# A change to a kernel

A Trainium2 kernel in Tile for eight cores. Each change is traced through the code before it is run; then its result is given, and at the end why.

## The inputs

From the reference program:

~~~python
kernel_name = 'mk_seq_preln_d1_jaxref_r8_28afbf'
~~~

The reference program's inputs, by name, type and shape, before any split over the cores:

~~~text
L0_attn_x: bfloat16 [8, 1024, 128]
L0_attn_w_wave: bfloat16 [128, 24]
L0_attn_b_wave: bfloat16 [24]
L0_attn_w_query: bfloat16 [128, 128]
L0_attn_b_query: bfloat16 [128]
L0_attn_key_weight: bfloat16 [16]
L0_attn_w_se1: bfloat16 [128, 32]
L0_attn_b_se1: bfloat16 [32]
L0_attn_w_se2: bfloat16 [32, 128]
L0_attn_b_se2: bfloat16 [128]
L0_attn_w_out: bfloat16 [128, 128]
L0_ffn_shared_w1: bfloat16 [512, 128]
L0_ffn_shared_w2: bfloat16 [128, 512]
L0_ffn_experts_w1: bfloat16 [8, 512, 128]
L0_ffn_experts_w2: bfloat16 [8, 128, 512]
L0_ffn_gate_w: bfloat16 [8, 128]
~~~

## The kernel

This version passes the check below.

~~~python
import numpy as np
import ml_dtypes
import concourse.bass as bass
import concourse.tile as tile
from concourse import mybir
F32 = mybir.dt.float32
BF16 = mybir.dt.bfloat16
U16 = mybir.dt.uint16
I16 = mybir.dt.int16
OP = mybir.AluOpType
ACT = mybir.ActivationFunctionType
AX = mybir.AxisListType
NT = 8
NA = 17
NE = 8
DELTA = 2.0 ** -12
def input_shard_spec():
    return {"L0_attn_x": (("core_a", "core_b", "hbm"), None, None)}
def _consts():
    bf = ml_dtypes.bfloat16
    ident = np.eye(128, dtype=np.float32)
    center = ident - 1.0 / 128
    m = np.arange(128, dtype=np.float32)
    lk = np.zeros((128, 7, 2, 128), np.float32)
    for di in range(7):
        d = di - 3
        for ab in range(2):
            lk[0:6:2, di, ab, :] = m + ab
            lk[1:6:2, di, ab, :] = -1.0
            lk[6:9, di, ab, :] = 128.0 * d
            lk[9, di, ab, :] = -DELTA
            lk[10, di, ab, :] = 0.5 if ab == 0 else -0.5
    perm = ident.reshape(128, 8, 16).transpose(0, 2, 1).reshape(128, 128)
    cb = np.concatenate([ident, center, lk.reshape(128, -1), perm], axis=1).astype(bf)
    p = np.arange(128, dtype=np.float32)[:, None]
    t = np.arange(8, dtype=np.float32)[None, :]
    rep = lambda v: np.broadcast_to(np.asarray(v, np.float32)[None, :], (128, len(v)))
    cf = np.concatenate([
        p + 128 * t,
        p,
        rep(np.arange(-16, 17)),
        rep(np.arange(17)),
        rep(np.arange(8)),
        rep([-0.5]),
        rep(np.arange(17) - 100.0),
        (np.arange(128)[:, None] % 16 == np.arange(16)[None, :]),
        (np.arange(128)[:, None] // 16 == np.arange(8)[None, :]),
        rep([1e-5]),
    ], axis=1).astype(np.float32)
    return cb, cf
def kernel(tc, ins, outs):
    nc = tc.nc
    out = outs[0]
    x_d = ins["L0_attn_x"]
    cb_np, cf_np = _consts()
    cb_d = nc.inline_tensor(cb_np, name="cbf")
    cf_d = nc.inline_tensor(cf_np, name="cff")
    from contextlib import ExitStack
    with ExitStack() as st:
        const = st.enter_context(tc.sbuf_pool(name="const", bufs=1))
        work = st.enter_context(tc.sbuf_pool(name="work", bufs=1))
        rot = st.enter_context(tc.sbuf_pool(name="rot", bufs=2))
        ps_v = st.enter_context(tc.psum_pool(name="ps_v", bufs=2))
        ps_o = st.enter_context(tc.psum_pool(name="ps_o", bufs=1))
        ps_h = st.enter_context(tc.psum_pool(name="ps_h", bufs=4))
        ps_y = st.enter_context(tc.psum_pool(name="ps_y", bufs=1))
        xs = const.tile([128, NT, 128], BF16, name="xs")
        x_v = x_d[0].rearrange("(t p) d -> p t d", p=128)
        cb1 = const.tile([128, 256], BF16, name="cb1")
        nc.sync.dma_start(out=xs[:, 0:4, :], in_=x_v[:, 0:4, :])
        nc.scalar.dma_start(out=cb1[:], in_=cb_d[:, 0:256])
        nc.sync.dma_start(out=xs[:, 4:8, :], in_=x_v[:, 4:8, :])
        wcat = const.tile([128, 152], BF16, name="wcat")
        nc.scalar.dma_start(out=wcat[:, 24:152], in_=ins["L0_attn_w_query"][:, :])
        nc.gpsimd.dma_start(out=wcat[:, 0:24], in_=ins["L0_attn_w_wave"][:, :])
        bcat = const.tile([128, 40], BF16, name="bcat")
        nc.gpsimd.dma_start(out=bcat[:, 0:24], in_=ins["L0_attn_b_wave"][:].partition_broadcast(128))
        NCF = cf_np.shape[1]
        cf = const.tile([128, NCF], F32, name="cf")
        nc.sync.dma_start(out=cf[:], in_=cf_d[:, :])
        cb2 = const.tile([128, 7 * 2 * 128], BF16, name="cb2")
        nc.vector.memset(cb2[:], 0.0)
        nc.sync.dma_start(out=cb2[0:12], in_=cb_d[0:12, 256:256 + 7 * 2 * 128])
        bq = const.tile([128, 1], BF16, name="bq")
        nc.sync.dma_start(out=bq[:], in_=ins["L0_attn_b_query"][:].unsqueeze(1))
        nc.sync.dma_start(out=bcat[:, 24:40], in_=ins["L0_attn_key_weight"][:].partition_broadcast(128))
        ident = cb1[:, 0:128]
        center = cb1[:, 128:256]
        lk = cb2[:].rearrange("k (d a m) -> k d a m", d=7, a=2)
        l_idx = cf[:, 0:8]
        l_loc = cf[:, 8:9]
        sgrid = cf[:, 9:42]
        agrid = cf[:, 42:59]
        eidx = cf[:, 59:67]
        nhalf = cf[:, 67:68]
        agm = cf[:, 68:85]
        kmask = cf[:, 85:101]
        hmask = cf[:, 101:109]
        won = const.tile([128, 161], BF16, name="won")
        wo = const.tile([128, 161], BF16, name="wo")
        wse2n = const.tile([32, 128], BF16, name="wse2n")
        wse2 = const.tile([32, 128], BF16, name="wse2")
        bse1 = const.tile([32, 1], BF16, name="bse1")
        perm = const.tile([128, 128], BF16, name="perm")
        nc.sync.dma_start(out=won[:, 0:32], in_=ins["L0_attn_w_se1"][:, :])
        nc.sync.dma_start(out=won[:, 32:160], in_=ins["L0_attn_w_out"][:, :])
        nc.sync.dma_start(out=won[:, 160:161], in_=ins["L0_attn_b_se2"][:].unsqueeze(1))
        nc.sync.dma_start(out=wse2n[:], in_=ins["L0_attn_w_se2"][:, :])
        nc.sync.dma_start(out=bse1[:], in_=ins["L0_attn_b_se1"][:].unsqueeze(1))
        nc.sync.dma_start(out=perm[:], in_=cb_d[:, 2048:2176])
        wse1 = wo[:, 0:32]
        wout = wo[:, 32:160]
        gw = const.tile([8, 128], BF16, name="gw")
        nc.sync.dma_start(out=gw[:], in_=ins["L0_ffn_gate_w"][:, :])
        xr = const.tile([128, 2, 4, 128], BF16, name="xr")
        nc.sync.dma_start(out=xr[:], in_=x_d[0].rearrange("(g p i) d -> p g i d", g=2, i=4))
        w1T = const.tile([128, 36, 128], BF16, name="w1T")
        w2T = const.tile([128, 4, 1024], BF16, name="w2T")
        w2Ts = const.tile([128, 4, 128], BF16, name="w2Ts")
        def load_experts(after):
            for dst, src in ((w1T[:, 32:36, :].rearrange("p c h -> p (c h)").unsqueeze(1), ins["L0_ffn_shared_w1"][:, :]),
                             (w2Ts[:], ins["L0_ffn_shared_w2"][:, :]),
                             (w1T[:, 0:32, :].rearrange("p c h -> p (c h)").unsqueeze(1), ins["L0_ffn_experts_w1"].rearrange("e h d -> (e h) d")),
                             (w2T[:], ins["L0_ffn_experts_w2"].rearrange("e d h -> (e d) h"))):
                dma = nc.sync.dma_start_transpose(out=dst, in_=src)
                tc.add_manual_dep(dma.ins, after.ins.name, mybir.DependencyInfo(mybir.DependencyClass.NoSync, mybir.DependencyReason.DATA),
                                  reason="after the handshake")
        bcf = const.tile([128, 24], F32, name="bcf")
        bqf = const.tile([128, 1], F32, name="bqf")
        keys = const.tile([128, 8], F32, name="keys")
        kcol = const.tile([128, 17], F32, name="kcol")
        bsef = const.tile([128, 2], F32, name="bsef")
        HB = []
        for a in range(NA):
            w = 1 if a < 8 else (2 if a < 16 else 3)
            L = 128 * (2 * w + 1)
            zpad = (L - 160 - 32 * a) // 2
            bufs = []
            for i in range(1):
                h = const.tile([128, 2, L], BF16, name=f"H{a}_{i}")
                if zpad > 0:
                    nc.gpsimd.memset(h[:, :, 0:zpad], 0.0)
                    nc.gpsimd.memset(h[:, :, L - zpad:L], 0.0)
                bufs.append(h)
            HB.append((bufs, w, zpad))
        PC = {}
        def codes(P, js=(0, 1)):
            dmax = 3 if P < 3 else 1
            dmin = -3 if P > 0 else -1
            if P not in PC:
                c0 = 112 if dmax == 3 else (3 - dmax) * 128
                c1 = 784 if dmin == -3 else (3 - dmin) * 128 + 128
                PC[P] = (rot.tile([128, 2, 2, 896], I16, name="AB", bufs=2), rot.tile([128, 2, 896], BF16, name="C", bufs=2),
                         rot.tile([128, 2, 160], BF16, name="C0", bufs=2), c0, c1)
            AB = PC[P][0]
            for j in js:
                for ab in range(2):
                    parts = [[d for d in (3, 2, 1, 0) if d <= dmax], [d for d in (-1, -2, -3) if d >= dmin]]
                    for dl in parts:
                        pu = ps_h.tile([128, 512], F32, name="pu", tag="h")
                        o = 0
                        first = None
                        for d in dl:
                            l0, l1 = (112, 128) if d == 3 else ((0, 16) if d == -3 else (0, 128))
                            if first is None:
                                first = (3 - d) * 128 + l0
                            nc.tensor.matmul(pu[:, o:o + l1 - l0], lk[:, d + 3, ab, :], rows[:, 2 * P + j, l0:l1], start=True, stop=True)
                            o += l1 - l0
                        nc.scalar.copy(AB[:, j, ab, first:first + o], pu[:, 0:o])
        def products(P):
            AB, C, C0, c0, c1 = PC[P]
            nc.vector.tensor_tensor(out=C[:, :, c0:c1], in0=AB[:, :, 0, c0:c1], in1=AB[:, :, 1, c0:c1], op=OP.mult)
            nc.vector.tensor_tensor(out=C0[:], in0=AB[:, :, 0, 368:528], in1=AB[:, :, 1, 368:528], op=OP.add)
        def hits(P, a):
            _, C, C0, c0, c1 = PC[P]
            bufs, w, zpad = HB[a]
            H = bufs[0]
            b0 = (3 - w) * 128
            lo = max(b0 + zpad, c0)
            hi = min(b0 + zpad + 160 + 32 * a, c1)
            eng = nc.gpsimd if (P, a) == (0, 16) else nc.vector
            if a == 0:
                nc.vector.tensor_scalar(out=H[:, :, 368 - b0:528 - b0], in0=C0[:], scalar1=0.0, scalar2=None, op0=OP.is_equal)
            else:
                eng.tensor_scalar(out=H[:, :, lo - b0:hi - b0], in0=C[:, :, lo:hi], scalar1=float(a * a), scalar2=None, op0=OP.is_equal)
        px = ps_h.tile([128, NT, 128], BF16, name="px", tag="h")
        xT = const.tile([128, NT, 128], BF16, name="xT")
        warm = const.tile([128, 2], F32, name="warm")
        whi = const.tile([128, 152], BF16, name="whi")
        wlo = const.tile([128, 152], BF16, name="wlo")
        stats = work.tile([128, NT, 6], F32, name="stats")
        mv = work.tile([128, NT, 2], F32, name="mv")
        rstd = work.tile([128, NT], F32, name="rstd")
        xn = const.tile([128, NT, 128], BF16, name="xn")
        xnv = xn[:].rearrange("p t (d h) -> p t d h", h=8)
        rhl = work.tile([128, 2, NT], BF16, name="rhl")
        rb = work.tile([128, NT * 128], F32, name="rb")
        zT = work.tile([128, NT * 128], F32, name="zT")
        SW = [128, NT, 24]
        zw_ = work.tile(SW, F32, name="zw_")
        th = work.tile([128, NT, 3, 8], F32, name="th")
        s3 = work.tile([128, NT, 3], F32, name="s3")
        fr = work.tile([128, NT], F32, name="fr")
        lp = work.tile([128, NT], F32, name="lp")
        lpg = work.tile([128, NT], F32, name="lpg")
        dec = work.tile([128, NT], F32, name="dec")
        rd = work.tile([128, NT], F32, name="rd")
        rq = work.tile([128, NT, 2], F32, name="rq")
        sp = work.tile([128, NT, 12], BF16, name="sp")
        r1 = work.tile([128, NT, 2], F32, name="r1")
        r2 = work.tile([128, NT, 2], F32, name="r2")
        rows = work.tile([128, NT, 128], BF16, name="rows")
        def transpose_x(hh):
            for i in range(4 * hh, 4 * hh + 4):
                nc.tensor.transpose(px[:, i, :], xs[:, i, :], ident)
            nc.scalar.copy(xT[:, 4 * hh:4 * hh + 4, :], px[:, 4 * hh:4 * hh + 4, :])
        def normalize(tiles, eng):
            for i in tiles:
                eng.tensor_scalar(out=xnv[:, i], in0=xs[:, i, :].rearrange("p (h d) -> p d h", h=8), scalar1=mv[:, i, 0:1], scalar2=rstd[:, i:i + 1],
                                        op0=OP.subtract, op1=OP.mult)
        SH = [128, NT, 33]
        SA = [128, NT, NA]
        ST = [128, NT, 8, NA]
        SG = [128, NT, 8]
        pos = work.tile(SH, F32, name="pos")
        v1 = work.tile(SH, F32, name="v1")
        vld = work.tile(SH, F32, name="vld")
        enx = work.tile(SA, F32, name="enx")
        cnt = work.tile(SA, BF16, name="cnt")
        am = work.tile(SA, F32, name="am")
        am2 = work.tile(SA, F32, name="am2")
        ac = work.tile(SA, F32, name="ac")
        amx = work.tile([128, NT, 2], F32, name="amx")
        g = work.tile(SG, F32, name="g")
        mx = work.tile(SG, F32, name="mx")
        mx2 = work.tile(SG, F32, name="mx2")
        S4 = [128, 4, 8, NA]
        env = work.tile(SA, BF16, name="env")
        t = work.tile(ST, F32, name="t")
        e = work.tile(ST, BF16, name="e")
        ee = work.tile(ST, BF16, name="ee")
        ne = work.tile(ST, BF16, name="ne")
        wt = const.tile([128, NT, NA, 8], BF16, name="wt")
        zsum = work.tile(SG, F32, name="zsum")
        zw = work.tile(SG, F32, name="zw")
        def table_exp(hh):
            eng = nc.vector if hh == 0 else nc.gpsimd
            q4 = slice(4 * hh, 4 * hh + 4)
            eng.tensor_tensor(out=t[:, q4], in0=ac[:, q4].unsqueeze(2).to_broadcast(S4), in1=g[:, q4].unsqueeze(3).to_broadcast(S4), op=OP.mult)
            eng.tensor_tensor(out=t[:, q4], in0=t[:, q4], in1=mx[:, q4].unsqueeze(3).to_broadcast(S4), op=OP.subtract)
            nc.scalar.activation(e[:, q4], t[:, q4], ACT.Exp)
        def table_norm(hh):
            q4 = slice(4 * hh, 4 * hh + 4)
            nc.vector.tensor_tensor(out=ne[:, q4], in0=e[:, q4], in1=cnt[:, q4].unsqueeze(2).to_broadcast(S4), op=OP.mult)
            nc.vector.tensor_reduce(out=zsum[:, q4], in_=ne[:, q4], axis=AX.X, op=OP.add)
            nc.vector.tensor_tensor(out=ne[:, q4], in0=ne[:, q4], in1=env[:, q4].unsqueeze(2).to_broadcast(S4), op=OP.mult)
            nc.vector.tensor_reduce(out=zw[:, q4], in_=ne[:, q4], axis=AX.X, op=OP.add)
            nc.gpsimd.tensor_tensor(out=ee[:, q4], in0=e[:, q4], in1=env[:, q4].unsqueeze(2).to_broadcast(S4), op=OP.mult)
            nc.vector.scalar_tensor_tensor(out=zw[:, q4], in0=zsum[:, q4], scalar=1e-8, in1=zw[:, q4], op0=OP.mult, op1=OP.add)
            nc.vector.reciprocal(zw[:, q4], zw[:, q4])
            return nc.vector.tensor_tensor(out=wt[:, q4].rearrange("p t a h -> p t h a"), in0=ee[:, q4], in1=zw[:, q4].unsqueeze(3).to_broadcast(S4), op=OP.mult)
        order = {mybir.EngineType.PE, mybir.EngineType.Activation, mybir.EngineType.DVE, mybir.EngineType.Pool}
        with tc.manual_schedule(engines=order):
            nc.vector.memset(warm[:, 0:1], 0.0)
            nc.vector.memset(warm[:, 1:2], 1e-5)
            nc.vector.memset(rows[:], 0.0)
            eps = warm[:, 1:2]
            nc.gpsimd.tensor_copy(bcf[:], bcat[:, 0:24])
            nc.gpsimd.memset(sp[:, :, 10:12], 1.0)
            nc.scalar.activation(warm[:, 0:1], warm[:, 0:1], ACT.Sqrt)
            transpose_x(0)
            pc = ps_h.tile([128, 152], F32, name="pc", tag="h")
            nc.tensor.matmul(pc[:], center, wcat[:], start=True, stop=True)
            nc.scalar.copy(whi[:], pc[:])
            transpose_x(1)
            for i in range(NT):
                nc.vector.bn_stats(out=stats[:, i, :], in_=xs[:, i, :])
            for i in range(NT):
                nc.vector.bn_aggr(out=mv[:, i, :], in_=stats[:, i, :])
            nc.vector.tensor_tensor(out=wlo[:], in0=pc[:], in1=whi[:], op=OP.subtract)
            nc.scalar.activation(rstd[:], mv[:, :, 1], ACT.Sqrt, bias=eps)
            nc.vector.reciprocal(rstd[:], rstd[:])
            nc.vector.tensor_copy(rhl[:, 0], rstd[:])
            pzw = ps_y.tile([128, NT, 24], F32, name="pzw", tag="py")
            for i in range(NT):
                nc.tensor.matmul(pzw[:, i, :], xT[:, i, :], whi[:, 0:24], start=True, stop=False)
                nc.tensor.matmul(pzw[:, i, :], xT[:, i, :], wlo[:, 0:24], start=False, stop=True)
            nc.vector.tensor_tensor(out=zw_[:], in0=pzw[:], in1=rstd[:].unsqueeze(2).to_broadcast(SW), op=OP.mult)
            nc.vector.tensor_tensor(out=rhl[:, 1], in0=rstd[:], in1=rhl[:, 0], op=OP.subtract)
            nc.vector.tensor_tensor(out=zw_[:], in0=zw_[:], in1=bcf[:].unsqueeze(1).to_broadcast(SW), op=OP.add)
            nc.scalar.activation(zw_[:], zw_[:], ACT.Silu)
            zw4 = zw_[:].rearrange("p t (k h) -> p t k h", k=3)
            nc.scalar.activation(th[:, :, 0:3:2, :], zw4[:, :, 0:3:2, :], ACT.Tanh, scale=0.5)
            nc.scalar.activation(th[:, :, 1, :], zw4[:, :, 1, :], ACT.Tanh)
            nc.gpsimd.tensor_copy(bqf[:], bq[:])
            nc.gpsimd.tensor_tensor(out=kcol[:, 0:16], in0=bcat[:, 24:40], in1=kmask, op=OP.mult)
            nc.vector.tensor_reduce(out=kcol[:, 16:17], in_=kcol[:, 0:16], axis=AX.X, op=OP.add)
            normalize(range(0, 4), nc.vector)
            nc.vector.tensor_scalar(out=keys[:], in0=hmask, scalar1=kcol[:, 16:17], scalar2=None, op0=OP.mult)
            pzs = []
            for hh in range(2):
                prb = ps_h.tile([128, 512], F32, name="prb", tag="h")
                for i in range(4):
                    for k in range(2):
                        nc.tensor.matmul(prb[:, 128 * i:128 * i + 128], rhl[:, k, 4 * hh + i:4 * hh + i + 1].to_broadcast([128, 128]), ident,
                                         start=(k == 0), stop=(k == 1))
                nc.scalar.copy(rb[:, 512 * hh:512 * hh + 512], prb[:])
                pz = ps_v.tile([128, 512], F32, name="pz", tag="pv")
                xh = xT[:, 4 * hh:4 * hh + 4, :].rearrange("p t l -> p (t l)")
                nc.tensor.matmul(pz[:], whi[:, 24:152], xh, start=True, stop=False)
                nc.tensor.matmul(pz[:], wlo[:, 24:152], xh, start=False, stop=True)
                pzs.append(pz)
            nc.vector.tensor_reduce(out=s3[:], in_=th[:], axis=AX.X, op=OP.add)
            nc.vector.tensor_scalar(out=fr[:], in0=s3[:, :, 0], scalar1=7.5 / 8, scalar2=8.5, op0=OP.mult, op1=OP.add)
            nc.vector.tensor_scalar(out=lp[:], in0=s3[:, :, 1], scalar1=2.0, scalar2=l_loc, op0=OP.mult, op1=OP.add)
            nc.vector.reciprocal(rq[:, :, 0], fr[:])
            nc.vector.scalar_tensor_tensor(out=lpg[:], in0=s3[:, :, 1], scalar=2.0, in1=l_idx, op0=OP.mult, op1=OP.add)
            nc.vector.tensor_tensor(out=rq[:, :, 1], in0=lp[:], in1=rq[:, :, 0], op=OP.mult)
            nc.vector.tensor_scalar(out=dec[:], in0=s3[:, :, 2], scalar1=4.75 / 8, scalar2=5.25, op0=OP.mult, op1=OP.add)
            nc.vector.tensor_copy(sp[:, :, 0:2], rq[:])
            nc.vector.tensor_scalar(out=dec[:], in0=dec[:], scalar1=0.1, scalar2=None, op0=OP.max)
            nc.vector.tensor_tensor(out=r1[:], in0=rq[:], in1=sp[:, :, 0:2], op=OP.subtract)
            nc.vector.reciprocal(rd[:], dec[:])
            nc.vector.tensor_copy(sp[:, :, 2:4], r1[:])
            nc.vector.tensor_copy(sp[:, :, 6:10:3], sp[:, :, 0:1].to_broadcast([128, NT, 2]))
            nc.vector.tensor_tensor(out=r2[:], in0=r1[:], in1=sp[:, :, 2:4], op=OP.subtract)
            nc.vector.tensor_copy(sp[:, :, 7], r1[:, :, 0])
            nc.vector.tensor_copy(sp[:, :, 4:6], r2[:])
            nc.vector.tensor_copy(sp[:, :, 8], r2[:, :, 0])
            nc.vector.scalar_tensor_tensor(out=rd[:], in0=rd[:], scalar=-1.0, in1=fr[:], op0=OP.mult, op1=OP.mult)
            pr0 = ps_o.tile([12, 4, 128], BF16, name="pr0", tag="po")
            for i in range(2):
                nc.tensor.transpose(pr0[:, i, :], sp[:, i, :], ident)
            nc.gpsimd.tensor_tensor(out=pos[:], in0=sgrid.unsqueeze(1).to_broadcast(SH), in1=fr[:].unsqueeze(2).to_broadcast(SH), op=OP.mult)
            nc.gpsimd.tensor_tensor(out=pos[:], in0=pos[:], in1=lpg[:].unsqueeze(2).to_broadcast(SH), op=OP.add)
            nc.gpsimd.tensor_tensor(out=enx[:], in0=agrid.unsqueeze(1).to_broadcast(SA), in1=rd[:].unsqueeze(2).to_broadcast(SA), op=OP.mult)
            pz1 = work.tile([128, 512], F32, name="pz1s")
            nc.scalar.copy(pz1[:], pzs[1][:])
            nc.gpsimd.tensor_tensor(out=zT[:, 512:1024], in0=pz1[:], in1=rb[:, 512:1024], op=OP.mult)
            normalize(range(4, NT), nc.gpsimd)
            def query(hh):
                cs = slice(512 * hh, 512 * hh + 512)
                if hh == 0:
                    nc.vector.tensor_tensor(out=zT[:, cs], in0=pzs[hh][:], in1=rb[:, cs], op=OP.mult)
                nc.scalar.activation(zT[:, cs], zT[:, cs], ACT.Silu, bias=bqf[:])
            nc.scalar.copy(rows[0:12, 0:2, :], pr0[:, 0:2, :])
            query(0)
            codes(0)
            for i in range(2, 4):
                nc.tensor.transpose(pr0[:, i, :], sp[:, i, :], ident)
            query(1)
            nc.scalar.activation(env[:], enx[:], ACT.Exp)
            nc.scalar.copy(rows[0:12, 2:4, :], pr0[:, 2:4, :])
            def counts(hh):
                q4 = slice(4 * hh, 4 * hh + 4)
                A4 = [128, 4, NA]
                nc.vector.tensor_scalar(out=v1[:, q4], in0=pos[:, q4], scalar1=-DELTA, scalar2=None, op0=OP.is_ge)
                nc.vector.scalar_tensor_tensor(out=vld[:, q4], in0=pos[:, q4], scalar=1024.0 - DELTA, in1=v1[:, q4], op0=OP.is_lt, op1=OP.mult)
                nc.vector.tensor_copy(cnt[:, q4, 0:1], vld[:, q4, 16:17])
                nc.vector.tensor_tensor(out=cnt[:, q4, 1:17], in0=vld[:, q4, 17:33], in1=vld[:, q4, 0:16][:, :, ::-1], op=OP.add)
                for dst, val in ((am, agrid), (am2, agm)):
                    nc.vector.scalar_tensor_tensor(out=dst[:, q4], in0=cnt[:, q4], scalar=0.0, in1=val.unsqueeze(1).to_broadcast(A4), op0=OP.is_gt, op1=OP.mult)
                nc.vector.tensor_reduce(out=amx[:, q4, 0], in_=am2[:, q4], axis=AX.X, op=OP.min)
                nc.vector.tensor_reduce(out=amx[:, q4, 1], in_=am[:, q4], axis=AX.X, op=OP.max)
                nc.vector.tensor_scalar(out=amx[:, q4, 0], in0=amx[:, q4, 0], scalar1=100.0, scalar2=None, op0=OP.add)
                nc.vector.tensor_tensor(out=ac[:, q4], in0=agrid.unsqueeze(1).to_broadcast(A4), in1=amx[:, q4, 1:2].to_broadcast(A4), op=OP.min)
                nc.vector.tensor_tensor(out=ac[:, q4], in0=ac[:, q4], in1=amx[:, q4, 0:1].to_broadcast(A4), op=OP.max)
            counts(0)
            def scores(hh):
                q4 = slice(4 * hh, 4 * hh + 4)
                S3 = [128, 4, 8]
                pq = ps_y.tile(S3, F32, name="pq", tag="py")
                for i in range(4):
                    l0 = 512 * hh + 128 * i
                    nc.tensor.matmul(pq[:, i, :], zT[:, l0:l0 + 128], keys[:], start=True, stop=True)
                nc.vector.scalar_tensor_tensor(out=g[:, q4], in0=pq[:], scalar=0.25, in1=fr[:, q4].unsqueeze(2).to_broadcast(S3), op0=OP.mult, op1=OP.mult)
                nc.vector.tensor_tensor(out=mx[:, q4], in0=g[:, q4], in1=amx[:, q4, 0:1].to_broadcast(S3), op=OP.mult)
                nc.vector.tensor_tensor(out=mx2[:, q4], in0=g[:, q4], in1=amx[:, q4, 1:2].to_broadcast(S3), op=OP.mult)
                nc.vector.tensor_tensor(out=mx[:, q4], in0=mx[:, q4], in1=mx2[:, q4], op=OP.max)
            products(0)
            mark = nc.vector.tensor_copy(warm[:, 0:1], warm[:, 1:2])
            for a in range(4):
                hits(0, a)
            scores(0)
            table_exp(0)
            for a in range(4, 8):
                hits(0, a)
            codes(1)
            pr = ps_h.tile([12, 4, 128], BF16, name="pr", tag="h")
            for i in range(4):
                nc.tensor.transpose(pr[:, i, :], sp[:, i + 4, :], ident)
            nc.scalar.copy(rows[0:12, 4:8, :], pr[:])
            table_norm(0)
        load_experts(mark)
        gwT = const.tile([128, 8], BF16, name="gwT")
        def small_weights():
            pg = ps_h.tile([128, 8], BF16, name="pg", tag="h")
            nc.tensor.transpose(pg[:], gw[:], ident[0:8, 0:8])
            nc.scalar.copy(gwT[:], pg[:])
            pp = ps_h.tile([128, 161], F32, name="pp", tag="h")
            nc.tensor.matmul(pp[:], perm[:], won[:], start=True, stop=True)
            nc.scalar.copy(wo[:], pp[:])
            nc.scalar.activation(bsef[:, 1:2], wo[:, 160:161], ACT.Copy, scale=0.5)
        og = [const.tile([128, 4, 128], BF16, name=f"og{G}") for G in range(2)]
        steps = [(P, a0) for P in range(4) for a0 in range(0, NA, 4)]
        ahead = [2]
        def hits_until(n):
            while ahead[0] < min(n, len(steps)):
                P, a0 = steps[ahead[0]]
                for a in range(a0, min(a0 + 4, NA)):
                    hits(P, a)
                ahead[0] += 1
        gathered = {}
        weighted = {}
        PD = {}
        def pair(P, hooks={}):
            acc = [None, None]
            parts = [[], []]
            for a0 in range(0, NA, 4):
                na = min(4, NA - a0)
                if a0 == 0 and 0 < P < 3:
                    codes(P + 1)
                if a0 == 0 and P < 3:
                    products(P + 1)
                hits_until(steps.index((P, a0)) + 3)
                for j in range(2):
                    T = 2 * P + j
                    pv = ps_v.tile([128, 4, 128], F32, name="pv")
                    for a in range(a0, a0 + na):
                        bufs, w, zpad = HB[a]
                        H = bufs[0]
                        da = [d for d in range(-w, w + 1) if 0 <= T + d < NT]
                        for d in da:
                            mm = nc.tensor.matmul(pv[:, a - a0, :], H[:, j, (w - d) * 128:(w - d) * 128 + 128], xn[:, T + d, :],
                                             start=(d == da[0]), stop=(d == da[-1]))
                    pd = rot.tile([128, 4, 128], BF16, name="pd", bufs=10)
                    vs = rot.tile([128, 4, 128], BF16, name="vs", bufs=10)
                    nc.scalar.copy(vs[:, 0:na, :], pv[:, 0:na, :])
                    prod = nc.vector.tensor_tensor(out=pd[:, 0:na, :].rearrange("p a (d h) -> p a d h", h=8),
                                            in0=vs[:, 0:na, :].rearrange("p a (d h) -> p a d h", h=8),
                                            in1=wt[:, T, a0:a0 + na, :].unsqueeze(2).to_broadcast([128, na, 16, 8]), op=OP.mult)
                    if a0 == 0:
                        acc[j] = pd
                    elif a0 < 12 or (a0 == 12 and P >= 2):
                        prev, acc[j] = acc[j], rot.tile([128, 4, 128], BF16, name="ps", bufs=4)
                        nc.gpsimd.tensor_tensor(out=acc[j][:], in0=prev[:], in1=pd[:], op=OP.add)
                    elif P < 2:
                        parts[j] += [src[:, a, :] for src, n in (((acc[j], 4), (pd, 4)) if a0 == 12 else ((pd, 1),)) for a in range(n)]
                    else:
                        ph = rot.tile([128, 2, 128], BF16, name="phalf", bufs=4)
                        nc.gpsimd.tensor_tensor(out=ph[:], in0=acc[j][:, 0:2], in1=acc[j][:, 2:4], op=OP.add)
                        parts[j] = [ph[:, 0, :], ph[:, 1, :], pd[:, 0, :]]
                gathered[(P, a0)], weighted[(P, a0)] = mm.ins, prod.ins
                if a0 in hooks:
                    hooks[a0]()
            PD[P] = parts
        def finish(P):
            po = ps_o.tile([128, 2, 128], F32, name="po", tag="po")
            for j, parts in enumerate(PD[P]):
                for n, part in enumerate(parts):
                    nc.tensor.matmul(po[:, j, :], part, ident, start=(n == 0), stop=(n == len(parts) - 1))
            nc.scalar.copy(og[P // 2][:, 2 * (P % 2):2 * (P % 2) + 2, :], po[:])
        ST2 = {}
        def post(G):
            ogf = og[G][:].rearrange("p t l -> p (t l)")
            pz1 = ps_o.tile([32, 512], F32, name="pz1", tag="po")
            nc.tensor.matmul(pz1[:], wse1, ogf, start=True, stop=True)
            s1 = rot.tile([32, 512], BF16, name="s1")
            nc.scalar.activation(s1[:], pz1[:], ACT.Silu, bias=bsef[0:32, 0:1])
            pz2 = ps_o.tile([128, 512], F32, name="pz2", tag="po")
            nc.tensor.matmul(pz2[:], wse2[:], s1[:], start=True, stop=True)
            s2 = rot.tile([128, 512], BF16, name="s2")
            nc.scalar.activation(s2[:], pz2[:], ACT.Tanh, bias=bsef[:, 1:2], scale=0.5)
            gt = rot.tile([128, 512], BF16, name="gt")
            nc.vector.scalar_tensor_tensor(out=gt[:], in0=s2[:], scalar=1.0, in1=ogf, op0=OP.add, op1=OP.mult)
            pw_o = ps_o.tile([128, 4, 128], F32, name="pw_o", tag="po")
            for i in range(4):
                nc.tensor.matmul(pw_o[:, i, :], gt[:, i::4], wout, start=True, stop=True)
            so = rot.tile([128, 4, 128], F32, name="so", bufs=2)
            nc.scalar.activation(so[:], pw_o[:], ACT.Silu, scale=0.5)
            x2 = work.tile([128, 4, 128], F32, name=f"x2{G}")
            nc.vector.tensor_tensor(out=x2[:], in0=so[:], in1=xr[:, G], op=OP.add)
            st2 = work.tile([128, 4, 6], F32, name=f"st2{G}")
            mv2 = work.tile([128, 4, 2], F32, name=f"mv2{G}")
            rstd2 = work.tile([128, 4], F32, name=f"rstd2{G}")
            for i in range(4):
                nc.vector.bn_stats(out=st2[:, i, :], in_=x2[:, i, :])
            for i in range(4):
                nc.vector.bn_aggr(out=mv2[:, i, :], in_=st2[:, i, :])
            nc.gpsimd.tensor_scalar(out=rstd2[:], in0=mv2[:, :, 1], scalar1=1e-5, scalar2=None, op0=OP.add)
            nc.gpsimd.tensor_tensor(out=rstd2[:], in0=rstd2[:], in1=nhalf.to_broadcast([128, 4]), op=OP.pow)
            ST2[G] = x2, mv2, rstd2
        def route(G):
            x2, mv2, rstd2 = ST2[G]
            xn2 = rot.tile([128, 4, 128], BF16, name="xn2")
            for i in range(4):
                nc.vector.tensor_scalar(out=xn2[:, i, :], in0=x2[:, i, :], scalar1=mv2[:, i, 0:1], scalar2=rstd2[:, i:i + 1],
                                        op0=OP.subtract, op1=OP.mult)
            px2 = ps_o.tile([128, 4, 128], BF16, name="px2", tag="po")
            for i in range(4):
                nc.tensor.transpose(px2[:, i, :], xn2[:, i, :], ident)
            xT2 = rot.tile([128, 512], BF16, name="xT2")
            nc.scalar.copy(xT2[:], px2[:].rearrange("p t l -> p (t l)"))
            acc = work.tile([128, 4, 128], F32, name=f"acc{G}")
            ob = const.tile([128, 4, 128], BF16, name=f"ob{G}")
            gates = work.tile([128, 4, 8], F32, name=f"gates{G}")
            ST2[G] = (x2, xT2, gates, acc, ob)
        def gating(G):
            _, xT2, gates, _, _ = ST2[G]
            pl = ps_o.tile([128, 4, 8], F32, name="pl", tag="po")
            for i in range(4):
                nc.tensor.matmul(pl[:, i, :], xT2[:, 128 * i:128 * i + 128], gwT[:], start=True, stop=True)
            lg = work.tile([128, 4, 8], F32, name=f"lg{G}")
            nc.vector.tensor_copy(lg[:], pl[:])
            top = work.tile([128, 4, 8], F32, name=f"top{G}")
            tix = work.tile([128, 4, 8], U16, name=f"tix{G}")
            for i in range(4):
                nc.vector.max(out=top[:, i, :], in_=lg[:, i, :])
                nc.vector.max_index(out=tix[:, i, :], in_max=top[:, i, :], in_values=lg[:, i, :])
            tif = work.tile([128, 4, 2], F32, name=f"tif{G}")
            nc.vector.tensor_copy(tif[:], tix[:, :, 0:2])
            gd = work.tile([128, 4], F32, name=f"gd{G}")
            nc.vector.tensor_tensor(out=gd[:], in0=top[:, :, 0], in1=top[:, :, 1], op=OP.subtract)
            g2 = work.tile([128, 4, 2], F32, name=f"g2{G}")
            nc.scalar.activation(gd[:], gd[:], ACT.Tanh, scale=0.5)
            nc.vector.tensor_scalar(out=g2[:, :, 0], in0=gd[:], scalar1=0.5, scalar2=0.5, op0=OP.mult, op1=OP.add)
            nc.vector.tensor_scalar(out=g2[:, :, 1], in0=gd[:], scalar1=-0.5, scalar2=0.5, op0=OP.mult, op1=OP.add)
            gtmp = work.tile([128, 4, 8], F32, name=f"gtmp{G}")
            S8 = [128, 4, 8]
            for k, dst in ((0, gates), (1, gtmp)):
                nc.vector.tensor_tensor(out=dst[:], in0=eidx.unsqueeze(1).to_broadcast(S8), in1=tif[:, :, k:k + 1].to_broadcast(S8), op=OP.is_equal)
                nc.vector.tensor_tensor(out=dst[:], in0=dst[:], in1=g2[:, :, k:k + 1].to_broadcast(S8), op=OP.mult)
            nc.vector.tensor_tensor(out=gates[:], in0=gates[:], in1=gtmp[:], op=OP.add)
        YK = [0]
        def experts(G, exs, i0=0, ni=4, wide=True):
            x2, xT2, gates, acc, ob = ST2[G]
            per = 4 // ni
            for ex in exs:
                hs = rot.tile([128, 4, 512], BF16, name="hs", bufs=3)
                hv = hs[:].rearrange("p c f -> p (c f)")
                for b in range(ni):
                    ph = ps_h.tile([128, 512], F32, name="ph", tag="h")
                    for c in range(per):
                        nc.tensor.matmul(ph[:, 128 * ni * c:128 * ni * (c + 1)], w1T[:, 4 * ex + per * b + c, :],
                                         xT2[:, 128 * i0:128 * (i0 + ni)], start=True, stop=True)
                    nc.scalar.activation(hv[:, 512 * b:512 * b + 512], ph[:], ACT.Silu)
                if wide and YK[0] % 3:
                    py = ps_v.tile([128, 4, 128], F32, name="py", tag="pv")
                else:
                    py = ps_y.tile([128, 4, 128], F32, name="py", tag="py")
                YK[0] += 1
                for i in range(ni):
                    for c in range(4):
                        o = 128 * ni * c + 128 * i
                        w2 = w2Ts[:, c, :] if ex == 8 else w2T[:, c, 128 * ex:128 * ex + 128]
                        last = nc.tensor.matmul(py[:, i, :], hv[:, o:o + 128], w2, start=(c == 0), stop=(c == 3))
                if ex == 8:
                    nc.vector.tensor_tensor(out=acc[:, i0:i0 + ni], in0=py[:, 0:ni], in1=x2[:, i0:i0 + ni], op=OP.add)
                else:
                    dst = ob if ex == 7 else acc
                    for i in range(ni):
                        nc.vector.scalar_tensor_tensor(out=dst[:, i0 + i, :], in0=py[:, i, :], scalar=gates[:, i0 + i, ex:ex + 1], in1=acc[:, i0 + i, :],
                                                       op0=OP.mult, op1=OP.add)
            return last.ins
        every = {k: const.tile([128, 8, 128 * k[1]], BF16, name=f"every{k[0]}_{k[1]}")[:] for k in ((0, 4), (0, 2), (2, 2))}
        def send(G, i0=0, ni=4):
            ob = ST2[G][4]
            ev = every[(i0, ni)]
            with tc.collective(replica_groups=[list(range(8))], shared_outs=[ev], sems=1) as cc:
                (recv,) = cc.sems
                cc.remote_dma_broadcast_einops(ev, ob[:, i0:i0 + ni, :].rearrange("p t d -> p (t d)"), remote_sem=recv, repeat="R p f -> S p R f")
                cc.wait_inc(recv, 16, acquire=[ev])
            ov = out[:, 512 * G:512 * G + 512, :].rearrange("r (p i) d -> p r i d", i=4)[:, :, i0:i0 + ni, :].rearrange("p r i d -> p r (i d)")
            nc.sync.dma_start(out=ov[:, 0:4], in_=ev[:, 0:4])
            nc.scalar.dma_start(out=ov[:, 4:8], in_=ev[:, 4:8])
        def held(key, *fns):
            def run():
                with tc.issue_after(gathered[key]), tc.issue_after(weighted[key]):
                    for f in fns:
                        f()
            return run
        pair(0, {16: held((0, 16), lambda: counts(1), lambda: scores(1))})
        pair(1, {0: held((1, 0), lambda: table_exp(1)), 8: held((1, 8), lambda: table_norm(1), lambda: finish(0))})
        nc.gpsimd.tensor_copy(bsef[0:32, 0:1], bse1[:])
        nc.gpsimd.tensor_copy(wse2[:].rearrange("k (d h) -> k d h", h=8), wse2n[:].rearrange("k (h d) -> k d h", h=8))
        small_weights()
        pair(2, {4: held((2, 4), lambda: finish(1), lambda: post(0))})
        pair(3, {4: held((3, 4), lambda: route(0)), 8: held((3, 8), lambda: finish(2)), 16: held((3, 16), lambda: gating(0))})
        with tc.issue_after(experts(0, [8, 0], wide=False)):
            finish(3)
        experts(0, [1], wide=False)
        post(1)
        with tc.issue_after(experts(0, [2, 3])):
            route(1)
            gating(1)
        experts(0, [4, 5, 6, 7])
        send(0)
        experts(1, [8, 0, 1, 2])
        for i0, ni in ((0, 2), (2, 2)):
            experts(1, [3, 4, 5, 6, 7], i0, ni)
            send(1, i0, ni)
~~~

## The check

Each version is built for the chip and then run in the instruction-level simulator with its race detector on. The run must end, and the outputs must be finite and agree with the reference within bounds. A version can fail by a data race, a semaphore race, a deadlock, NaN or inf, wrong values, a read of memory that it has not written, or a refusal by the build. The simulator fills memory that was never written with NaN and refuses most reads of bytes that still belong to an earlier tile. Tile gives a tile its slot at its first write; tiles of one tag take their slots in the order in which the code first writes them, while other ready work may be reordered; a deadlock over slots is found when the kernel is built.

## Change 1, to the kernel above

~~~diff
--- before.py
+++ after.py
@@ -178,7 +178,7 @@
             b0 = (3 - w) * 128
             lo = max(b0 + zpad, c0)
             hi = min(b0 + zpad + 160 + 32 * a, c1)
-            eng = nc.gpsimd if (P, a) == (0, 16) else nc.vector
+            eng = nc.gpsimd if (P == 0 and a >= 15) else nc.vector
             if a == 0:
                 nc.vector.tensor_scalar(out=H[:, :, 368 - b0:528 - b0], in0=C0[:], scalar1=0.0, scalar2=None, op0=OP.is_equal)
             else:
@@ -251,9 +251,10 @@
             nc.scalar.activation(e[:, q4], t[:, q4], ACT.Exp)
         def table_norm(hh):
             q4 = slice(4 * hh, 4 * hh + 4)
-            nc.vector.tensor_tensor(out=ne[:, q4], in0=e[:, q4], in1=cnt[:, q4].unsqueeze(2).to_broadcast(S4), op=OP.mult)
+            eng = nc.vector if hh == 0 else nc.gpsimd
+            eng.tensor_tensor(out=ne[:, q4], in0=e[:, q4], in1=cnt[:, q4].unsqueeze(2).to_broadcast(S4), op=OP.mult)
             nc.vector.tensor_reduce(out=zsum[:, q4], in_=ne[:, q4], axis=AX.X, op=OP.add)
-            nc.vector.tensor_tensor(out=ne[:, q4], in0=ne[:, q4], in1=env[:, q4].unsqueeze(2).to_broadcast(S4), op=OP.mult)
+            eng.tensor_tensor(out=ne[:, q4], in0=ne[:, q4], in1=env[:, q4].unsqueeze(2).to_broadcast(S4), op=OP.mult)
             nc.vector.tensor_reduce(out=zw[:, q4], in_=ne[:, q4], axis=AX.X, op=OP.add)
             nc.gpsimd.tensor_tensor(out=ee[:, q4], in0=e[:, q4], in1=env[:, q4].unsqueeze(2).to_broadcast(S4), op=OP.mult)
             nc.vector.scalar_tensor_tensor(out=zw[:, q4], in0=zsum[:, q4], scalar=1e-8, in1=zw[:, q4], op0=OP.mult, op1=OP.add)
@@ -414,8 +415,7 @@
         weighted = {}
         PD = {}
         def pair(P, hooks={}):
-            acc = [None, None]
-            parts = [[], []]
+            parts = []
             for a0 in range(0, NA, 4):
                 na = min(4, NA - a0)
                 if a0 == 0 and 0 < P < 3:
@@ -423,6 +423,8 @@
                 if a0 == 0 and P < 3:
                     products(P + 1)
                 hits_until(steps.index((P, a0)) + 3)
+                vs = rot.tile([128, 2, 4, 128], BF16, name="vs", bufs=5)
+                pd = rot.tile([128, 2, 4, 128], BF16, name="pd", bufs=5)
                 for j in range(2):
                     T = 2 * P + j
                     pv = ps_v.tile([128, 4, 128], F32, name="pv")
@@ -433,53 +435,51 @@
                         for d in da:
                             mm = nc.tensor.matmul(pv[:, a - a0, :], H[:, j, (w - d) * 128:(w - d) * 128 + 128], xn[:, T + d, :],
                                              start=(d == da[0]), stop=(d == da[-1]))
-                    pd = rot.tile([128, 4, 128], BF16, name="pd", bufs=10)
-                    vs = rot.tile([128, 4, 128], BF16, name="vs", bufs=10)
-                    nc.scalar.copy(vs[:, 0:na, :], pv[:, 0:na, :])
-                    prod = nc.vector.tensor_tensor(out=pd[:, 0:na, :].rearrange("p a (d h) -> p a d h", h=8),
-                                            in0=vs[:, 0:na, :].rearrange("p a (d h) -> p a d h", h=8),
-                                            in1=wt[:, T, a0:a0 + na, :].unsqueeze(2).to_broadcast([128, na, 16, 8]), op=OP.mult)
-                    if a0 == 0:
-                        acc[j] = pd
-                    elif a0 < 12 or (a0 == 12 and P >= 2):
-                        prev, acc[j] = acc[j], rot.tile([128, 4, 128], BF16, name="ps", bufs=4)
-                        nc.gpsimd.tensor_tensor(out=acc[j][:], in0=prev[:], in1=pd[:], op=OP.add)
-                    elif P < 2:
-                        parts[j] += [src[:, a, :] for src, n in (((acc[j], 4), (pd, 4)) if a0 == 12 else ((pd, 1),)) for a in range(n)]
-                    else:
-                        ph = rot.tile([128, 2, 128], BF16, name="phalf", bufs=4)
-                        nc.gpsimd.tensor_tensor(out=ph[:], in0=acc[j][:, 0:2], in1=acc[j][:, 2:4], op=OP.add)
-                        parts[j] = [ph[:, 0, :], ph[:, 1, :], pd[:, 0, :]]
+                    nc.scalar.copy(vs[:, j, 0:na, :], pv[:, 0:na, :])
+                prod = nc.vector.tensor_tensor(out=pd[:, :, 0:na, :].rearrange("p j a (d h) -> p j a d h", h=8),
+                                               in0=vs[:, :, 0:na, :].rearrange("p j a (d h) -> p j a d h", h=8),
+                                               in1=wt[:, 2 * P:2 * P + 2, a0:a0 + na, :].unsqueeze(3).to_broadcast([128, 2, na, 16, 8]), op=OP.mult)
+                if a0 == 0:
+                    acc = pd
+                elif a0 < 12 or (a0 == 12 and P >= 2):
+                    prev, acc = acc, rot.tile([128, 2, 4, 128], BF16, name="ps", bufs=3)
+                    nc.gpsimd.tensor_tensor(out=acc[:], in0=prev[:], in1=pd[:], op=OP.add)
+                elif P < 2:
+                    parts += [(src, a) for src, n in (((acc, 4), (pd, 4)) if a0 == 12 else ((pd, 1),)) for a in range(n)]
+                else:
+                    ph = rot.tile([128, 2, 2, 128], BF16, name="phalf", bufs=2)
+                    nc.gpsimd.tensor_tensor(out=ph[:], in0=acc[:, :, 0:2], in1=acc[:, :, 2:4], op=OP.add)
+                    parts = [(ph, 0), (ph, 1), (pd, 0)]
                 gathered[(P, a0)], weighted[(P, a0)] = mm.ins, prod.ins
                 if a0 in hooks:
                     hooks[a0]()
             PD[P] = parts
         def finish(P):
             po = ps_o.tile([128, 2, 128], F32, name="po", tag="po")
-            for j, parts in enumerate(PD[P]):
-                for n, part in enumerate(parts):
-                    nc.tensor.matmul(po[:, j, :], part, ident, start=(n == 0), stop=(n == len(parts) - 1))
+            for j in range(2):
+                for n, (src, a) in enumerate(PD[P]):
+                    nc.tensor.matmul(po[:, j, :], src[:, j, a, :], ident, start=(n == 0), stop=(n == len(PD[P]) - 1))
             nc.scalar.copy(og[P // 2][:, 2 * (P % 2):2 * (P % 2) + 2, :], po[:])
         ST2 = {}
         def post(G):
             ogf = og[G][:].rearrange("p t l -> p (t l)")
             pz1 = ps_o.tile([32, 512], F32, name="pz1", tag="po")
             nc.tensor.matmul(pz1[:], wse1, ogf, start=True, stop=True)
-            s1 = rot.tile([32, 512], BF16, name="s1")
+            s1 = rot.tile([32, 512], BF16, name="s1", bufs=1)
             nc.scalar.activation(s1[:], pz1[:], ACT.Silu, bias=bsef[0:32, 0:1])
             pz2 = ps_o.tile([128, 512], F32, name="pz2", tag="po")
             nc.tensor.matmul(pz2[:], wse2[:], s1[:], start=True, stop=True)
-            s2 = rot.tile([128, 512], BF16, name="s2")
+            s2 = rot.tile([128, 512], BF16, name="s2", bufs=1)
             nc.scalar.activation(s2[:], pz2[:], ACT.Tanh, bias=bsef[:, 1:2], scale=0.5)
-            gt = rot.tile([128, 512], BF16, name="gt")
+            gt = rot.tile([128, 512], BF16, name="gt", bufs=1)
             nc.vector.scalar_tensor_tensor(out=gt[:], in0=s2[:], scalar=1.0, in1=ogf, op0=OP.add, op1=OP.mult)
             pw_o = ps_o.tile([128, 4, 128], F32, name="pw_o", tag="po")
             for i in range(4):
                 nc.tensor.matmul(pw_o[:, i, :], gt[:, i::4], wout, start=True, stop=True)
-            so = rot.tile([128, 4, 128], F32, name="so", bufs=2)
+            so = rot.tile([128, 4, 128], F32, name="so", bufs=1)
             nc.scalar.activation(so[:], pw_o[:], ACT.Silu, scale=0.5)
             x2 = work.tile([128, 4, 128], F32, name=f"x2{G}")
-            nc.vector.tensor_tensor(out=x2[:], in0=so[:], in1=xr[:, G], op=OP.add)
+            (nc.vector if G else nc.gpsimd).tensor_tensor(out=x2[:], in0=so[:], in1=xr[:, G], op=OP.add)
             st2 = work.tile([128, 4, 6], F32, name=f"st2{G}")
             mv2 = work.tile([128, 4, 2], F32, name=f"mv2{G}")
             rstd2 = work.tile([128, 4], F32, name=f"rstd2{G}")
@@ -492,7 +492,7 @@
             ST2[G] = x2, mv2, rstd2
         def route(G):
             x2, mv2, rstd2 = ST2[G]
-            xn2 = rot.tile([128, 4, 128], BF16, name="xn2")
+            xn2 = rot.tile([128, 4, 128], BF16, name="xn2", bufs=1)
             for i in range(4):
                 nc.vector.tensor_scalar(out=xn2[:, i, :], in0=x2[:, i, :], scalar1=mv2[:, i, 0:1], scalar2=rstd2[:, i:i + 1],
                                         op0=OP.subtract, op1=OP.mult)
~~~

### Trace

1. Hunks in order.
 - `hits`: (0, 15) joins (0, 16) on Pool; touches H15 and C.
 - `table_norm`: for hh = 1 the two `ne` products move to Pool; touches `ne`, `e`, `cnt`, `env`.
 - `pair`: `vs` and `pd` become `[128, 2, 4, 128]` with `bufs=5`, one per (P, a0). One product covers both j. `ps` has 3 slots and `phalf` 2; `parts` becomes a list of (tile, a).
 - `finish`: indexes `src[:, j, a, :]`.
 - `post` and `route`: `s1`, `s2`, `gt`, `so`, `xn2` go to one slot; the `x2` add for G = 0 moves to Pool.

2. `hits(0, 15)` on Pool. For a = 15, w = 2, L = 640 and zpad = (640 - 160 - 480) / 2 = 0. With P = 0, c0 = 112, c1 = 640 and b0 = 128, so lo = 128 and hi = min(768, 640) = 640. It writes H[0:512]. The matmuls for T = 0 and 1 skip d = -2, since `0 <= T + d < NT` fails, so columns 512:640 go unread. Source and destination are SBUF bf16, legal for Pool. `hits(1, 15)` later writes H15 from DVE, and Tile orders it after the matmul reads. Closed.

3. `table_norm(1)` on Pool. `ne = e * cnt` reads SBUF tiles with three free dims, [4, 8, 17]. The DVE reduce then reads `ne`, and the in-place Pool product with `env` must follow it. Both edges cross engines through tracked tiles, so Tile gives them semaphores. `e` for hh = 1 is written by `table_exp(1)` at hook (1, 0), and `cnt` by `counts(1)` at hook (0, 16); both precede. `wt` for T = 4 to 7 is first read in pair 2. Each Q7 core reads only its own partitions, so the Pool-to-Pool chain crosses no core. Closed.

4. Are five `pd` slots enough, given that `finish` comes late?
 - Pair 0 writes a0 = 0, 4, 8, 12, 16 into slots 0 to 4. The first three are read by the Pool adds and freed. `pd(12)`, `pd(16)` and the second `ps` wait for `finish(0)`.
 - Before `finish(0)`, which sits in hook (1, 8), pair 1 writes three: a0 = 0, 4, 8. That makes 2 + 3 = 5, an exact fit. `pd` of (1, 12) waits for the `finish(0)` matmuls, which need nothing from it.
 - Pair 2 reaches hook (2, 4) with 2 held and 2 new. Pair 3 reaches hook (3, 8) with only `pd(16)` held and 3 new. No cycle.

5. `ps` with three slots. Before `finish(0)`, the live ones are pair 0's last, plus `ps` of (1, 4) and of (1, 8), the latter written while the former is read: three. In pair 2, `ps` of (2, 4) is written with pair 1's last still held: two. After `finish(1)` at most two are live. `phalf` holds one for P = 2 and one for P = 3: two slots. `vs` is released by its product. No slot deadlock appears.

6. Are unwritten bytes read? At a0 = 16, na = 1, and only `vs[:, j, 0:1]` and `pd[:, :, 0:1]` are written. The parts take (pd, 0) alone. The adds that read the whole `pd[:]` run only at a0 <= 12, where na = 4. Closed.

7. The sum order in `finish`. For P < 2 the list is acc 0 to 3, pd 0 to 3, then (pd16, 0), nine parts per j with `start` at n = 0. For P >= 2 it is three parts. The two j groups run one after another in one bank, so the second `start` clears bits of a group already complete. Values match the old order.

8. One-slot tiles. `s1` of post(1) waits for the matmul of post(0). `gt`, `so` and `xn2` likewise wait for readers traced earlier, and none of those readers waits on post(1). The Pool add for `x2` reads `so` and `xr`, both SBUF. Closed.

9. Space. `ps` goes from 4 × 1024 to 3 × 2048 bytes, +2048. `pd`, `vs` and `phalf` stay at 10240, 10240 and 2048. `s1`, `s2`, `gt` and `xn2` give back 1024 each and `so` 2048, together 6144. The total falls by 4096 bytes per partition, so a layout that fitted still fits.

10. Is the merged product a legal operand set? The new lines are
`in1=wt[:, 2 * P:2 * P + 2, a0:a0 + na, :].unsqueeze(3).to_broadcast([128, 2, na, 16, 8])`
against `pd[:, :, 0:na, :].rearrange("p j a (d h) -> p j a d h", h=8)`.
 `wt` is `[128, NT, NA, 8]`, so its steps are j 136, a 8, d 0, h 1. With na = 4 the counts are 2, 4, 16, 8.
 Can dims merge? h into d: no, since d steps 0 where 8 would be needed. d into a: the a step is 8, but 16 × 0 = 0. a into j: 4 × 8 = 32, but j steps 136. Four free dims remain in `in1`.
 `pd` and `vs` are contiguous, with j 512, a 128, d 8, h 1, and would collapse; `in1` cannot.

11. How many dims does the instruction hold? The Trainium skill's page on DVE scalar operands and state names the two-tensor layout `s3s3d3_tt` and describes it as three 3-D patterns. Its SBUF page says the partition count travels separately as `num_active_channels`, so those three are element dims. The old product used a, d, h: exactly three. The other `tensor_tensor` calls stop at three too: `table_exp` has [4, 8, 17], and the `wt` write has t, h, a. The new product needs a fourth. At a0 = 16, na = 1 drops the a dim and three remain, but a0 = 0, 4, 8, 12 each need four.

12. Could something split it? No printed line splits the call, and `prod` is used as one instruction through `prod.ins`. Whether the builder splits a pattern that is too deep cannot be seen from the printed lines. The first such instruction is traced at pair(0), a0 = 0.

13. Weighing. Slots, ordering, space and values all close. The one open fault is the product with four unmergeable free dims in `in1`, where the layout has room for three. It is met at build, before any run, on every schedule. The forecast is a refusal by the build; the remaining doubt is whether the builder accepts or splits a fourth dim.

Verdict before the run: the build refuses it (chance of passing: 36 in 100).

### Result

The version passed the check.

## Why change 1 passed

A near version was refused by the build:

~~~text
ValueError: Not enough space for pool "rot" with 76.25 kb per partition, max_allocated=0 in MemoryType.SB. There was 74.875 kb per partition left
Pool allocated at kernel.py:72
~~~

From that version to this one:

~~~diff
--- before.py
+++ after.py
@@ -466,16 +466,16 @@
             pz1 = ps_o.tile([32, 512], F32, name="pz1", tag="po")
             nc.tensor.matmul(pz1[:], wse1, ogf, start=True, stop=True)
-            s1 = rot.tile([32, 512], BF16, name="s1")
+            s1 = rot.tile([32, 512], BF16, name="s1", bufs=1)
             nc.scalar.activation(s1[:], pz1[:], ACT.Silu, bias=bsef[0:32, 0:1])
             pz2 = ps_o.tile([128, 512], F32, name="pz2", tag="po")
             nc.tensor.matmul(pz2[:], wse2[:], s1[:], start=True, stop=True)
-            s2 = rot.tile([128, 512], BF16, name="s2")
+            s2 = rot.tile([128, 512], BF16, name="s2", bufs=1)
             nc.scalar.activation(s2[:], pz2[:], ACT.Tanh, bias=bsef[:, 1:2], scale=0.5)
-            gt = rot.tile([128, 512], BF16, name="gt")
+            gt = rot.tile([128, 512], BF16, name="gt", bufs=1)
             nc.vector.scalar_tensor_tensor(out=gt[:], in0=s2[:], scalar=1.0, in1=ogf, op0=OP.add, op1=OP.mult)
             pw_o = ps_o.tile([128, 4, 128], F32, name="pw_o", tag="po")
             for i in range(4):
                 nc.tensor.matmul(pw_o[:, i, :], gt[:, i::4], wout, start=True, stop=True)
-            so = rot.tile([128, 4, 128], F32, name="so", bufs=2)
+            so = rot.tile([128, 4, 128], F32, name="so", bufs=1)
             nc.scalar.activation(so[:], pw_o[:], ACT.Silu, scale=0.5)
             x2 = work.tile([128, 4, 128], F32, name=f"x2{G}")
@@ -493,5 +493,5 @@
         def route(G):
             x2, mv2, rstd2 = ST2[G]
-            xn2 = rot.tile([128, 4, 128], BF16, name="xn2")
+            xn2 = rot.tile([128, 4, 128], BF16, name="xn2", bufs=1)
             for i in range(4):
                 nc.vector.tensor_scalar(out=xn2[:, i, :], in0=x2[:, i, :], scalar1=mv2[:, i, 0:1], scalar2=rstd2[:, i:i + 1],
~~~

What decides between the two versions is SBUF space in pool `rot`. The limit is from the message: 74.875 kb per partition, which is 76672 bytes.

The old kernel's `rot` tags sum to 76032 bytes, or 74.25 kb. The merged tiles leave `pd` and `vs` at 10240 bytes each and `phalf` at 2048. `ps`, however, goes from four slots of 1024 to three of 2048, which adds 2048. That gives 78080 bytes, or 76.25 kb, exactly the figure in the near version's refusal, 1.375 kb too much.

The lines that differ set `bufs=1` on `s1`, `s2`, `gt`, `so` and `xn2`. They give back 1024 + 1024 + 1024 + 2048 + 1024 = 6144 bytes, so this version needs 71936 bytes, 70.25 kb, and fits with 4.625 kb to spare.

One slot is enough. Each of these tiles is read within the same `post` or `route` call, and the call for G = 0 is traced before the call for G = 1, so the second write waits only for earlier readers.

The merged product has four element dims in `in1` that cannot collapse. The pass shows that the build accepts it. The SBUF page describes an operand by the 4-D tensor layout, with partitions counted separately in `num_active_channels`. A run on a chip: not run.

The trace in hindsight. Step 11 went wrong, and steps 12 and 13 built on it. It took "three 3-D patterns" of `s3s3d3_tt` as the only form a two-tensor product can have. The page names that layout to say that it carries no immediate; it does not say that `tensor_tensor` has no other layout.

The same step drew `num_active_channels` from the SBUF page but passed over the sentence beside it, which gives an operand the 4-D tensor layout. With the partitions counted apart, that leaves room for `[2, na, 16, 8]`. That sentence does not by itself promise the form for this instruction, but it removes the ground for forecasting a refusal.

Step 10's count of four free dims is right. Step 9's saving of 4096 bytes is right too: 76032 falls to 71936. It gave no total, so it did not show that the merge alone would overflow. Steps 4 and 5 rightly find no cycle over slots. Step 4 is stricter than it needs to be: the Pool adds free pair 1's first three `pd` tiles as they free pair 0's, so `pd` of (1, 12) need not wait for `finish(0)`. The one fault that the trace suspected, a fourth dim, is in the passing version and is no fault there.

To carry over. When a change merges tiles and regroups their slots, add up every tag of the pool in bytes, since fewer but larger slots can grow it past the limit. Do not read one named instruction layout as the limit for every form of the operation when another page gives operands a 4-D layout.
